# A change to a kernel

A Trainium2 kernel in Tile for eight cores. Each change is traced through the code before it is run; then its result is given, and at the end why.

## The inputs

From the reference program:

~~~python
kernel_name = 'mk_sandwich_d1_jaxref_r4_60825c'
~~~

The reference program's inputs, by name, type and shape, before any split over the cores:

~~~text
L0_attn_hidden_states: bfloat16 [4, 1024, 512]
L0_attn_Wq: bfloat16 [2048, 512]
L0_attn_bq: bfloat16 [2048]
L0_attn_Wk: bfloat16 [512, 512]
L0_attn_bk: bfloat16 [512]
L0_attn_Wv: bfloat16 [512, 512]
L0_attn_bv: bfloat16 [512]
L0_attn_Wo: bfloat16 [512, 2048]
L0_ffn_gate_w: bfloat16 [32, 512]
L0_ffn_bias_corr: bfloat16 [32]
L0_ffn_up_w: bfloat16 [32, 256, 512]
L0_ffn_down_w: bfloat16 [32, 512, 256]
L0_ffn_shared_up_w: bfloat16 [1024, 512]
L0_ffn_shared_down_w: bfloat16 [512, 1024]
~~~

## The kernel

This version passes the check below. Lines that stand in the diff are not repeated here, as marked.

~~~python
import contextlib
import numpy as np
import concourse.bass as bass
import concourse.tile as tile
from concourse import mybir
from concourse.libnrt import PhysicalAddress, get_dma_mask_from_physical, logical_to_physical_core_id
F = mybir.dt.float32
B = mybir.dt.bfloat16
U32 = mybir.dt.uint32
A = mybir.AluOpType
AF = mybir.ActivationFunctionType
X = mybir.AxisListType.X
PSUM = bass.MemoryType.PSUM
POOL = mybir.EngineType.Pool
GROUPS = [list(range(8))]
PAD = -(2.0 ** 99)
HIT = -(2.0 ** 100)
def input_shard_spec():
    c8 = ("core_a", "core_b", "hbm")
    return {
        "L0_attn_hidden_states": (("core_a", "core_b"), "hbm", None),
        "L0_attn_Wq": (c8, None),
        "L0_attn_Wo": (None, c8),
        "L0_ffn_up_w": (c8, None, None),
        "L0_ffn_down_w": (c8, None, None),
        "L0_ffn_shared_up_w": (c8, None),
        "L0_ffn_shared_down_w": (None, c8),
    }
def _phys(arm, rank):
    return logical_to_physical_core_id(arm.logical - arm.logical % 8 + rank)
def _mask(arm, src, dst):
    return get_dma_mask_from_physical(_phys(arm, src), _phys(arm, dst))
def _send(cc, arm, dst_rank, out_ap, in_ap, sem):
    pa = PhysicalAddress.from_phys(_phys(arm, dst_rank))
    cc.remote_dma(out_ap, in_ap, remote_sem=sem, pid=pa.pnc, routing_id=pa.rid,
                  dma_engine_mask=_mask(arm, arm.logical % 8, dst_rank))
def _constants():
    p = np.arange(128)
    e, rt = p // 32, p % 32
    c = {}
    c["ident"] = np.eye(128)
    c["tri"] = (p[:, None] <= p[None, :])
    same = e[:, None] == e[None, :]
    c["pre"] = same & (rt[:, None] < rt[None, :])
    c["inc"] = same & (rt[:, None] <= rt[None, :])
    c["iota"] = np.tile(np.arange(256)[None, :], (128, 1))
    c["row"] = np.stack([512 * (rt // 4) + 256 * (rt % 4 // 2), rt % 2], 1)
    cb = np.concatenate([np.asarray(v, np.float32) for v in c.values()], 1)
    cols, off = {}, 0
    for k, v in c.items():
        cols[k] = (off, v.shape[1])
        off += v.shape[1]
    f = {}
    f["slot"] = p[:, None] + 128 * np.arange(2)[None, :]
    f["trash"] = 3840.0 + p[:, None] + 128 * (np.arange(8)[None, :] % 2)
    cf = np.concatenate([np.asarray(v, np.float32) for v in f.values()], 1)
    off = 0
    for k, v in f.items():
        cols[k] = (off, v.shape[1])
        off += v.shape[1]
    return cb, cf, cols
def kernel(tc, ins, outs):
    import ml_dtypes
    nc = tc.nc
    V = nc.vector
    i = {k[3:]: v[tuple(slice(None) for _ in v.shape)] for k, v in ins.items()}
    out = outs[0][:, :, :]
    xin = i["attn_hidden_states"]
    cb_, cf_, ccol = _constants()
    ctb = nc.inline_tensor(cb_.astype(ml_dtypes.bfloat16), name="ctb")
    ctf = nc.inline_tensor(cf_, name="ctf")
    xg = nc.dram_tensor("xg", [4096, 512], B)
    dense = nc.dram_tensor("dense", [4096 + 256, 512], B)
    with contextlib.ExitStack() as st:
        sb = st.enter_context(tc.tile_pool(name="sb", bufs=1))
        wk = st.enter_context(tc.tile_pool(name="wk", bufs=2))
        ps = st.enter_context(tc.tile_pool(name="ps", bufs=1, space=PSUM))
        def trp():
            return ps.tile([128, 8, 128], B, name="tr", tag="mm", bufs=4)
        def mmp(shape):
            return ps.tile(shape, F, name="mm", tag="mm", bufs=4)
        def pair(which):
            return ps.tile([128, 2, 512], F, name="pr" + which, tag="pr" + which)
        def after(dma, ins):
            tc.add_manual_dep(dma.ins, ins.ins.name,
                              mybir.DependencyInfo(mybir.DependencyClass.Sync, mybir.DependencyReason.DATA),
                              reason="the send takes the DMA engines first")
        def transpose8(blocks, dst, eng):
            tp = trp()
            for n, b_ in enumerate(blocks):
                nc.tensor.transpose(tp[:, n, :], b_, ident)
            n = len(blocks)
            if eng == "a":
                nc.scalar.copy(dst, tp[:, 0:n, :])
            else:
                V.tensor_copy(dst, tp[:, 0:n, :])
        nc.scalar.preload_act_table_set("natural_log_exp_and_others")
# ... lines 98 to 108 stand in the diff
        la = nc.scalar.dma_start
# ... lines 110 to 133 stand in the diff
            return (csf if name in ("slot", "trash") else cst)[:, o:o + n]
        ident = C("ident")
        iota = C("iota")
        ones = sb.tile([128, 128], B, name="ones")
        V.memset(ones[:], 1.0)
        def const(v, name):
            t_ = sb.tile([128, 1], F, name=name)
            V.memset(t_[:], v)
            return t_
        eps5, eps6, neg1 = const(1e-5, "eps5"), const(1e-6, "eps6"), const(-1.0, "neg1")
        def ln_stats(src, name):
            s6 = wk.tile([128, 6], F, name=name + "6", tag="s6")
            V.bn_stats(s6[:], src)
            mv = wk.tile([128, 2], F, name=name + "mv", tag="mv")
            V.bn_aggr(mv[:], s6[:])
            rs = wk.tile([128, 1], F, name=name + "rs", tag="rs")
            nc.scalar.activation(rs[:], mv[:, 1:2], AF.Ln, bias=eps5[:])
# ... lines 151 to 157 stand in the diff
            transpose8([xn[:, t, cc * 128:cc * 128 + 128] for cc in range(4)],
                       xnT[:, :, t * 128:t * 128 + 128], "a")
# ... lines 160 to 180 stand in the diff
                transpose8([wkvn[:, n, j, cc * 128:cc * 128 + 128] for cc in (2 * a, 2 * a + 1) for j in range(4)],
                           wT[:, 2 * a:2 * a + 2, :], "av"[a])
        gwp = trp()
        for cc in range(4):
            nc.tensor.transpose(gwp[:, cc, 0:32], gwn[:, cc * 128:cc * 128 + 128], ident[0:32, 0:32])
        gwT = sb.tile([128, 4, 32], B, name="gwT")
        V.tensor_copy(gwT[:], gwp[:, 0:4, 0:32])
        bvp = mmp([128, 512])
        nc.tensor.matmul(bvp[:], lhsT=ones[0:1, :], rhs=brow[0:1, 512:1024], start=True, stop=True)
        bvb = sb.tile([128, 4, 128], F, name="bvb")
        nc.scalar.copy(bvb[:].rearrange("p g e -> p (g e)"), bvp[:])
        sk = sb.tile([128, 4, 512], B, name="sk", tag="S")
        vx = sb.tile([128, 4, 4, 129], B, name="vx", tag="T")
        nc.gpsimd.memset(vx[:, :, :, 128:129], 1.0)
        for t in range(4):
            kp = mmp([128, 512])
            for cc in range(4):
                nc.tensor.matmul(kp[:], lhsT=xnT[:, cc, t * 128:t * 128 + 128], rhs=wkT[:, cc, :], start=cc == 0, stop=False)
            nc.tensor.matmul(kp[:], lhsT=ones[0:2, :], rhs=brow[:, 0:512], start=False, stop=True)
            ek = wk.tile([128, 512], B, name="ek", tag="em")
            nc.scalar.activation(ek[:], kp[:], AF.Exp, bias=neg1[:])
            V.scalar_tensor_tensor(out=sk[:, t, :], in0=ek[:], scalar=1.0, in1=kp[:], op0=A.min, op1=A.max)
            vp = mmp([128, 512])
            for cc in range(4):
                nc.tensor.matmul(vp[:], lhsT=xnT[:, cc, t * 128:t * 128 + 128], rhs=wvT[:, cc, :], start=cc == 0, stop=cc == 3)
            V.tensor_tensor(vx[:, t, :, 0:128], vp[:].rearrange("p (g e) -> p g e", g=4), bvb[:], A.add)
        kvs = sb.tile([128, 516], B, name="kvs")
        for g2 in range(2):
            kvp = mmp([128, 2, 129])
            for gg in range(2):
                g = g2 * 2 + gg
                for t in range(4):
                    nc.tensor.matmul(kvp[:, gg, :], lhsT=sk[:, t, g * 128:g * 128 + 128], rhs=vx[:, t, g, :], start=t == 0, stop=t == 3)
            if g2:
                V.tensor_copy(kvs[:, g2 * 258:g2 * 258 + 258], kvp[:].rearrange("p g e -> p (g e)"))
            else:
                nc.scalar.copy(kvs[:, g2 * 258:g2 * 258 + 258], kvp[:].rearrange("p g e -> p (g e)"))
        kvr = sb.tile([128, 516], B, name="kvr")
        with tc.collective(replica_groups=GROUPS, shared_outs=[kvr[:]], sems=1, stream="kv") as cc_:
            (s0,) = cc_.sems
            for arm in tc.SwitchCoreId([POOL], n=128):
# ... lines 222 to 256 stand in the diff
        bq1 = sb.tile([128, 16], F, name="bq1")
        V.tensor_copy(bq[:], bqp[:, 0, 0:16])
        V.tensor_scalar(bq1[:], bq[:], 1.0, None, A.add)
        kv = sb.tile([128, 4, 129], B, name="kv")
        ksb = sb.tile([128, 4, 128], B, name="ksb")
        def qhead(h):
            qp = mmp([128, 512])
            for cc in range(4):
                nc.tensor.matmul(qp[:], lhsT=wqT[:, h, cc, :], rhs=xnT[:, cc, :], start=cc == 0, stop=cc == 3)
            eq = wk.tile([128, 512], B, name="eq", tag="eq", bufs=3)
            nc.scalar.activation(eq[:], qp[:], AF.Exp, bias=bq[:, h:h + 1])
            em = wk.tile([128, 512], B, name="em", tag="em")
            V.tensor_scalar(em[:], eq[:], 1.0, None, A.min)
            V.scalar_tensor_tensor(out=sqT[:, h, :], in0=qp[:], scalar=bq1[:, h:h + 1], in1=em[:], op0=A.add, op1=A.max)
        rr = {}
        def norm(j):
            np_ = pair("n")
            for a in range(2):
                nc.tensor.matmul(np_[:, a, :], lhsT=ksb[:, j // 2, :], rhs=sqT[:, 2 * j + a, :], start=True, stop=True)
            r = rr[j] = wk.tile([128, 2, 512], F, name="r", tag="r")
            nc.scalar.activation(r[:], np_[:], AF.Ln, bias=eps6[:])
            nc.scalar.activation(r[:], r[:], AF.Exp, scale=-1.0)
        def attend(j):
            ap_ = pair("a")
# ... lines 281 to 287 stand in the diff
                V.tensor_copy(ksb[:], kv[:, :, 128:129].broadcast_to([128, 4, 128]))
            if j < 8:
                qhead(2 * j)
                qhead(2 * j + 1)
            if AHEAD <= j < 8 + AHEAD:
                norm(j - AHEAD)
            if j > AHEAD:
                attend(j - AHEAD - 1)
        gbp = mmp([128, 2, 32])
        nc.tensor.matmul(gbp[:, 0, :], lhsT=ones[0:1, :], rhs=gbr[:], start=True, stop=True)
        for cc in range(4):
            nc.tensor.matmul(gbp[:, 1, :], lhsT=ones[:], rhs=gwT[:, cc, :], start=cc == 0, stop=cc == 3)
        gbg = sb.tile([128, 2, 32], F, name="gbg")
        V.tensor_copy(gbg[:], gbp[:])
        gb, gsum = gbg[:, 0, :], gbg[:, 1, :]
# ... lines 303 to 314 stand in the diff
        wall = sb.tile([128, 32, 4], B, name="wall")
        gsp = sb.tile([128, 4, 12], F, name="gsp")
        mkp = sb.tile([128, 4, 36], F, name="mkp")
        m8 = sb.tile([128, 2, 4, 8], F, name="m8")
        nc.gpsimd.memset(gsp[:], PAD)
        nc.gpsimd.memset(mkp[:], PAD)
        cs = sb.tile([128, 4], F, name="cs")
        xgp = xg[:, :].rearrange("(r h p b) c -> h r p (b c)", r=8, h=2, b=2)
        zps = {}
        def proj(t):
            zps[t] = pair("na"[t % 2])
            for h in range(16):
                at = sqT[:, h, t * 128:t * 128 + 128]
# ... lines 328 to 398 stand in the diff
        cw = sb.tile([128, 2, 128], B, name="cw")
        V.tensor_copy(cw[:], cwp[:])
        win = sb.tile([128, 2, 128], B, name="win")
        with tc.collective(replica_groups=GROUPS, shared_outs=[win[:]], sems=1, stream="wt") as cc_:
            (s0,) = cc_.sems
# ... lines 404 to 409 stand in the diff
        nc.tensor.matmul(cpp[:, 1:2], lhsT=C("inc"), rhs=cin[:, 127:128], start=True, stop=True)
        cpi = sb.tile([128, 2], F, name="cpi")
        V.tensor_copy(cpi[:], cpp[:])
        oa = sb.tile([128, 256], B, name="oa")
        oh = sb.tile([128, 256], B, name="oh")
        cpb = sb.tile([128, 128], B, name="cpb")
        nc.scalar.activation(cpb[:], ones[:], AF.Copy, scale=cpi[:, 0:1])
        V.tensor_scalar(oa[:], iota, cpi[:, 1:2], None, A.is_ge)
        V.scalar_tensor_tensor(out=oh[:], in0=iota, scalar=cpi[:, 0:1], in1=oa[:], op0=A.is_ge, op1=A.subtract)
# ... lines 419 to 425 stand in the diff
        for s in range(8):
            l_, pr = ohs(s)
            gp = mmp([128, 130])
            tp_ = (pr.start, 0)
            nc.tensor.matmul(gp[:, 0:128], lhsT=l_, rhs=cin[pr, :], start=True, stop=False, tile_position=tp_)
            nc.tensor.matmul(gp[:, 0:128], lhsT=l_, rhs=cpb[pr, :], start=False, stop=True, tile_position=tp_)
            nc.tensor.matmul(gp[:, 128:130], lhsT=l_, rhs=C("row")[pr, :], start=True, stop=True, tile_position=tp_)
            j1 = wk.tile([128, 128], B, name="j1", tag="j1")
            V.tensor_scalar(j1[:], gp[:, 0:128], C("slot")[:, s % 2:s % 2 + 1], 0.0, A.is_le, A.add, accum_out=il[:, s:s + 1])
            V.tensor_scalar(rowf[:, s:s + 1], il[:, s:s + 1], 2.0, gp[:, 128:129], A.mult, A.add)
# ... lines 436 to 508 stand in the diff
                    nc.tensor.matmul(sp, lhsT=ident, rhs=part[:, t // 2, r_, (t % 2) * 512:(t % 2) * 512 + 512], start=False, stop=r_ == 7)
# ... lines 510 to 526 stand in the diff
~~~

## The check

Each version is built for the chip and then run in the instruction-level simulator with its race detector on. The run must end, and the outputs must be finite and agree with the reference within bounds. A version can fail by a data race, a semaphore race, a deadlock, NaN or inf, wrong values, a read of memory that it has not written, or a refusal by the build. The simulator fills memory that was never written with NaN and refuses most reads of bytes that still belong to an earlier tile. Tile gives a tile its slot at its first write; tiles of one tag take their slots in the order in which the code first writes them, while other ready work may be reordered; a deadlock over slots is found when the kernel is built.

## Change 1, to the kernel above

~~~diff
--- before.py
+++ after.py
@@ -98,11 +98,19 @@
         x = sb.tile([128, 4, 512], B, name="x")
         cst = sb.tile([128, cb_.shape[1]], B, name="cst")
         csf = sb.tile([128, cf_.shape[1]], F, name="csf")
-        wqn = sb.tile([128, 2, 512], B, name="wqn")
-        wkvn = sb.tile([128, 2, 4, 512], B, name="wkvn", tag="XE")
-        won = sb.tile([128, 4, 256], B, name="won")
-        sun = sb.tile([128, 512], B, name="sun")
-        sdn = sb.tile([128, 4, 128], B, name="sdn")
+        early = sb.tile([128, 16384], B, name="early", tag="FIN")
+        def part_of(o, cnt, pat=None, **kw):
+            ap = early[:, o:o + cnt]
+            return ap.rearrange(pat, **kw) if pat else ap
+        xnT = part_of(0, 2048, "p (a f) -> p a f", a=4)
+        wkvn = part_of(2048, 4096, "p (n a f) -> p n a f", n=2, a=4)
+        wkv = part_of(6144, 4096, "p (n a f) -> p n a f", n=2, a=4)
+        wqs = part_of(10240, 1024)
+        won = part_of(11264, 1024, "p (a f) -> p a f", a=4)
+        sun = part_of(12288, 512)
+        sdn = part_of(12800, 512, "p (a f) -> p a f", a=4)
+        wqn = part_of(13312, 1024, "p (a f) -> p a f", a=2)
+        xT = part_of(14336, 2048, "p (t a f) -> p t a f", t=4, a=4)
         eun = sb.tile([128, 4, 2, 512], B, name="eun", tag="HS")
         edn = sb.tile([128, 4, 4, 256], B, name="edn", tag="YE")
         ld = nc.sync.dma_start
@@ -110,24 +118,24 @@
         for t in range(4):
             ld(out=x[:, t, :], in_=xin[0, t * 128:(t + 1) * 128, :])
         la(out=cst[:], in_=ctb[:])
-        la(out=wqn[:], in_=i["attn_Wq"].rearrange("(h p) c -> p h c", p=128))
+        la(out=wqn, in_=i["attn_Wq"].rearrange("(h p) c -> p h c", p=128))
+        gwn = sb.tile([32, 512], B, name="gwn")
+        la(out=gwn[:], in_=i["ffn_gate_w"])
         ld(out=wkvn[:, 0], in_=i["attn_Wk"].rearrange("(j p) c -> p j c", p=128))
         ld(out=wkvn[:, 1], in_=i["attn_Wv"].rearrange("(j p) c -> p j c", p=128))
         brow = sb.tile([2, 1024], B, name="brow")
         nc.gpsimd.memset(brow[:, 0:512], 1.0)
         bqn = sb.tile([16, 128], B, name="bqn")
         gbr = sb.tile([1, 32], B, name="gbr")
-        gwn = sb.tile([32, 512], B, name="gwn")
         nc.gpsimd.dma_start(out=brow[0:1, 0:512], in_=i["attn_bk"].unsqueeze(0))
         nc.gpsimd.dma_start(out=brow[0:1, 512:1024], in_=i["attn_bv"].unsqueeze(0))
-        nc.gpsimd.dma_start(out=gwn[:], in_=i["ffn_gate_w"])
-        ld(out=won[:], in_=i["attn_Wo"].rearrange("(o p) e -> p o e", p=128))
-        ld(out=sun[:], in_=i["ffn_shared_up_w"])
-        ld(out=sdn[:], in_=i["ffn_shared_down_w"].rearrange("(o p) e -> p o e", p=128))
+        ld(out=won, in_=i["attn_Wo"].rearrange("(o p) e -> p o e", p=128))
+        ld(out=sun, in_=i["ffn_shared_up_w"])
+        ld(out=sdn, in_=i["ffn_shared_down_w"].rearrange("(o p) e -> p o e", p=128))
         nc.gpsimd.dma_start(out=bqn[:], in_=i["attn_bq"].rearrange("(h d) -> h d", d=128))
         nc.gpsimd.dma_start(out=gbr[:], in_=i["ffn_bias_corr"].unsqueeze(0))
         nc.gpsimd.dma_start(out=csf[:], in_=ctf[:])
-        zero = sb.tile([128, 1088], B, name="zero")
+        zero = sb.tile([128, 544], B, name="zero")
         nc.gpsimd.memset(zero[:], 0.0)
         def C(name):
             o, n = ccol[name]
@@ -151,7 +159,6 @@
             nc.scalar.activation(rs[:], rs[:], AF.Exp, scale=-0.5)
             return mv, rs
         xn = sb.tile([128, 4, 512], B, name="xn", tag="N")
-        xnT = sb.tile([128, 4, 512], B, name="xnT")
         def ln1(t):
             mv, rs = ln_stats(x[:, t, :], f"l1{t}")
             V.tensor_scalar(xn[:, t, :], x[:, t, :], mv[:, 0:1], rs[:], A.subtract, A.mult)
@@ -160,21 +167,21 @@
         big = sb.tile([128, 16384], B, name="big", tag="BIG")
         sqT = big[:, 0:8192].rearrange("p (h f) -> p h f", h=16)
         wqT = big[:, 8192:16384].rearrange("p (h c f) -> p h c f", h=16, c=4)
-        wqs = sb.tile([128, 1024], B, name="wqs")
+        for t in range(4):
+            transpose8([x[:, t, cc * 128:cc * 128 + 128] for cc in range(4)], xT[:, t], "a")
         ln1(0)
         transpose8([wqn[:, h, cc * 128:cc * 128 + 128] for h in range(2) for cc in range(4)],
-                   wqs[:].rearrange("p (h f) -> p h f", f=128), "v")
+                   wqs.rearrange("p (h f) -> p h f", f=128), "v")
         wqd = big[:, 8192:16384].rearrange("p (r f) -> p r f", r=8)
         with tc.collective(replica_groups=GROUPS, shared_outs=[wqd], sems=1, stream="wq") as cc_:
             (s0,) = cc_.sems
-            inc = cc_.remote_dma_broadcast_einops(wqd, wqs[:], remote_sem=s0, repeat="R p f -> S p R f")
+            inc = cc_.remote_dma_broadcast_einops(wqd, wqs, remote_sem=s0, repeat="R p f -> S p R f")
             wq_sent = cc_.last_trigger
             cc_.wait_inc(s0, inc, acquire=[wqd])
         after(ld(out=eun[:], in_=i["ffn_up_w"].rearrange("e (h p) d -> p e h d", p=128)), wq_sent)
         after(ld(out=edn[:], in_=i["ffn_down_w"].rearrange("e (o p) h -> p e o h", p=128)), wq_sent)
         for t in range(1, 4):
             ln1(t)
-        wkv = sb.tile([128, 2, 4, 512], B, name="wkv", tag="X1")
         wkT, wvT = wkv[:, 0], wkv[:, 1]
         for n, wT in ((0, wkT), (1, wvT)):
             for a in range(2):
@@ -222,35 +229,41 @@
                 r_ = arm.logical % 8
                 _send(cc_, arm, r_ ^ 1, kvr[:], kvs[:], s0)
                 cc_.wait_inc(s0, _mask(arm, r_ ^ 1, r_).bit_count(), acquire=[kvr[:]])
-        wst = sb.tile([128, 8, 2176], B, name="wst")
-        wos = sb.tile([128, 2176], B, name="wos")
+        wst = sb.tile([128, 8, 1152], B, name="wst", tag="WO")
+        sst = sb.tile([128, 8, 1024], B, name="sst")
+        wos = sb.tile([128, 1152], B, name="wos")
+        sos = sb.tile([128, 1024], B, name="sos")
         transpose8([won[:, ob, h * 128:h * 128 + 128] for h in range(2) for ob in range(4)],
                    wos[:, 0:1024].rearrange("p (h f) -> p h f", f=128), "v")
         transpose8([sun[:, cc * 128:cc * 128 + 128] for cc in range(4)] + [sdn[:, ob, :] for ob in range(4)],
-                   wos[:, 1024:2048].rearrange("p (h f) -> p h f", f=128), "a")
+                   sos[:].rearrange("p (h f) -> p h f", f=128), "a")
         wgp = mmp([128, 2, 32])
         for h in range(2):
             for ob in range(4):
                 nc.tensor.matmul(wgp[:, h, :], lhsT=won[:, ob, h * 128:h * 128 + 128], rhs=gwT[:, ob, :], start=ob == 0, stop=ob == 3)
-        wgo = wos[:, 2048:2176].rearrange("p (h a f) -> p h a f", h=2, a=2)
+        wgo = wos[:, 1024:1152].rearrange("p (h a f) -> p h a f", h=2, a=2)
         V.tensor_copy(wgo[:, :, 0, :], wgp[:])
         V.tensor_tensor(wgo[:, :, 1, :], wgp[:], wgo[:, :, 0, :], A.subtract)
         with tc.collective(replica_groups=GROUPS, shared_outs=[wst[:]], sems=1, stream="wo") as cc_:
             (s0,) = cc_.sems
             inc = cc_.remote_dma_broadcast_einops(wst[:], wos[:], remote_sem=s0, repeat="R p f -> S p R f")
+            cc_.wait_inc(s0, inc, acquire=[wst[:]])
+        with tc.collective(replica_groups=GROUPS, shared_outs=[sst[:]], sems=1, stream="sh") as cc_:
+            (s0,) = cc_.sems
+            inc = cc_.remote_dma_broadcast_einops(sst[:], sos[:], remote_sem=s0, repeat="R p f -> S p R f")
             wo_sent = cc_.last_trigger
-            cc_.wait_inc(s0, inc, acquire=[wst[:]])
-        dflat = dense[:, :].rearrange("(a b) c -> a (b c)", b=34).rearrange("a (n f) -> a n f", n=16)
+            cc_.wait_inc(s0, inc, acquire=[sst[:]])
+        dflat = dense[:, :].rearrange("(a b) c -> a (b c)", b=34).rearrange("a (n f) -> a n f", n=32)
         for n in range(4):
-            after(ld(out=dflat[:, 4 * n:4 * n + 4, :], in_=zero[:].unsqueeze(1).broadcast_to([128, 4, 1088])), wo_sent)
+            after(ld(out=dflat[:, 8 * n:8 * n + 8, :], in_=zero[:].unsqueeze(1).broadcast_to([128, 8, 544])), wo_sent)
         def woT(h):
             return wst[:, h // 2, (h % 2) * 512:(h % 2) * 512 + 512]
         def wg(h):
-            return wst[:, h // 2, 2048 + (h % 2) * 64:2048 + (h % 2) * 64 + 64]
+            return wst[:, h // 2, 1024 + (h % 2) * 64:1024 + (h % 2) * 64 + 64]
         def suT(hb, cc):
-            return wst[:, hb, 1024 + cc * 128:1024 + cc * 128 + 128]
+            return sst[:, hb, cc * 128:cc * 128 + 128]
         def sdT(hb):
-            return wst[:, hb, 1536:2048]
+            return sst[:, hb, 512:1024]
         bqp = trp()
         nc.tensor.transpose(bqp[:, 0, 0:16], bqn[:], ident[0:16, 0:16])
         bq = sb.tile([128, 16], F, name="bq")
@@ -281,7 +294,7 @@
             for a in range(2):
                 nc.tensor.matmul(ap_[:, a, :], lhsT=kv[:, j // 2, 0:128], rhs=sqT[:, 2 * j + a, :], start=True, stop=True)
             V.tensor_tensor(sqT[:, 2 * j:2 * j + 2, :], ap_[:], rr[j][:], A.mult)
-        AHEAD = 2
+        AHEAD = 1
         for j in range(8 + AHEAD + 1):
             if j == AHEAD:
                 V.tensor_tensor(kv[:].rearrange("p g e -> p (g e)"), kvs[:], kvr[:], A.add)
@@ -303,12 +316,10 @@
         lxp = mmp([128, 4, 32])
         lx = sb.tile([128, 4, 32], F, name="lx")
         for t in range(4):
-            xT = wk.tile([128, 4, 128], B, name="xT", tag="xT")
-            transpose8([x[:, t, cc * 128:cc * 128 + 128] for cc in range(4)], xT[:], "a")
             for cc in range(4):
-                nc.tensor.matmul(lxp[:, t, :], lhsT=xT[:, cc, :], rhs=gwT[:, cc, :], start=cc == 0, stop=cc == 3)
+                nc.tensor.matmul(lxp[:, t, :], lhsT=xT[:, t, cc, :], rhs=gwT[:, cc, :], start=cc == 0, stop=cc == 3)
         V.tensor_copy(lx[:], lxp[:])
-        x1 = sb.tile([128, 4, 512], F, name="x1", tag="X1")
+        x1 = sb.tile([128, 4, 512], F, name="x1")
         x1n = sb.tile([128, 4, 512], B, name="x1n", tag="S")
         x1T = sb.tile([128, 4, 512], B, name="x1T", tag="T")
         mall = sb.tile([128, 32, 4], B, name="mall")
@@ -328,71 +339,158 @@
                 nc.tensor.matmul(zps[t][:, 0, :], lhsT=at, rhs=woT(h), start=h == 0, stop=h == 15)
                 last = nc.tensor.matmul(zps[t][:, 1, 0:64], lhsT=at, rhs=wg(h), start=h == 0, stop=h == 15)
             return last
-        def post(t):
+        def norms(t):
             zp, lz = zps[t][:, 0, :], zps[t][:, 1, 0:64]
-            mv, rs = ln_stats(zp, f"l2{t}")
             u = x1[:, t, :]
+            st_ = {}
+            def stats(src, k):
+                s6 = wk.tile([128, 6], F, name=f"s6{k}{t}", tag="s6")
+                V.bn_stats(s6[:], src)
+                yield
+                mv = wk.tile([128, 2], F, name=f"mv{k}{t}", tag="mv" + k)
+                V.bn_aggr(mv[:], s6[:])
+                rs = wk.tile([128, 1], F, name=f"rs{k}{t}", tag="rs" + k)
+                nc.scalar.activation(rs[:], mv[:, 1:2], AF.Ln, bias=eps5[:])
+                nc.scalar.activation(rs[:], rs[:], AF.Exp, scale=-0.5)
+                st_[k] = mv, rs
+                yield
+            yield from stats(zp, "a")
+            mv, rs = st_["a"]
             V.scalar_tensor_tensor(out=u, in0=zp, scalar=rs[:], in1=x[:, t, :], op0=A.mult, op1=A.add)
-            mv2, rs2 = ln_stats(u, f"l3{t}")
+            yield
+            yield from stats(u, "b")
+            mv2, rs2 = st_["b"]
             lg = wk.tile([128, 32], F, name="lg", tag="lg")
             V.scalar_tensor_tensor(out=lg[:], in0=lz[:, 0:32], scalar=rs[:], in1=lx[:, t, :], op0=A.mult, op1=A.add)
+            yield
             V.scalar_tensor_tensor(out=lg[:], in0=lz[:, 32:64], scalar=rs[:], in1=lg[:], op0=A.mult, op1=A.add)
+            yield
             V.scalar_tensor_tensor(out=lg[:], in0=gsum, scalar=mv2[:, 0:1], in1=lg[:], op0=A.mult, op1=A.subtract)
-            ex = wk.tile([128, 32], F, name="ex", tag="ex")
-            nc.scalar.activation(ex[:], lg[:], AF.Exp, scale=rs2[:])
+            nc.scalar.activation(exs[:, t, :], lg[:], AF.Exp, scale=rs2[:])
+            yield
             nr = wk.tile([128, 1], F, name="nr", tag="nr")
             V.scalar_tensor_tensor(out=nr[:], in0=mv2[:, 0:1], scalar=-1.0, in1=rs2[:], op0=A.mult, op1=A.mult)
             nc.scalar.activation(x1n[:, t, :], u, AF.Identity, scale=rs2[:], bias=nr[:])
+            yield
             V.tensor_tensor(cs[:, t:t + 1], mv[:, 0:1], rs[:], A.mult)
+            yield
+        def route(t):
+            ex = exs[:, t, :]
             sc = wk.tile([128, 32], F, name="sc", tag="sc")
-            V.tensor_scalar(ex[:], ex[:], 1.0, None, A.add)
-            V.reciprocal(sc[:], ex[:])
+            V.tensor_scalar(ex, ex, 1.0, None, A.add)
+            yield
+            V.reciprocal(sc[:], ex)
+            yield
             scc = wk.tile([128, 32], F, name="scc", tag="scc")
             V.tensor_tensor(scc[:], sc[:], gb, A.add)
+            yield
             v4 = scc[:].rearrange("p (g k) -> p g k", k=4)
             mx = wk.tile([128, 8, 2], F, name="mx", tag="mx")
             sm = wk.tile([128, 8, 2], F, name="sm", tag="sm")
             V.tensor_tensor(mx[:], v4[:, :, 0:2], v4[:, :, 2:4], A.max)
             V.tensor_tensor(sm[:], v4[:, :, 0:2], v4[:, :, 2:4], A.add)
+            yield
             ga = wk.tile([128, 8], F, name="ga", tag="ga")
             gm = wk.tile([128, 8], F, name="gm", tag="gm")
             V.tensor_tensor(ga[:], mx[:, :, 0], mx[:, :, 1], A.add)
             V.tensor_tensor(gm[:], sm[:, :, 0], sm[:, :, 1], A.max)
+            yield
             V.tensor_tensor(gsp[:, t, 0:8], ga[:], gm[:], A.max)
+            yield
             V.max(m8[:, 0, t, :], gsp[:, t, :])
+            yield
             V.memset(m8[:, 0, t, 4:8], PAD)
+            yield
             gr = wk.tile([128, 12], F, name="gr", tag="gr")
             V.match_replace(gr[:], m8[:, 0, t, :], gsp[:, t, :], HIT)
+            yield
             V.scalar_tensor_tensor(out=mkp[:, t, 0:32].rearrange("p (g k) -> p g k", k=4),
                                    in0=gr[:, 0:8].unsqueeze(2).broadcast_to([128, 8, 4]), scalar=HIT,
                                    in1=v4, op0=A.is_equal, op1=A.mult)
+            yield
             V.max(m8[:, 1, t, :], mkp[:, t, :])
+            yield
             V.memset(m8[:, 1, t, 4:8], PAD)
+            yield
             mr = wk.tile([128, 36], F, name="mr", tag="mr")
             V.match_replace(mr[:], m8[:, 1, t, :], mkp[:, t, :], HIT)
+            yield
             w = wk.tile([128, 32], F, name="w", tag="w")
             ss = wk.tile([128, 2], F, name="ss", tag="ss")
             V.scalar_tensor_tensor(out=w[:], in0=mr[:, 0:32], scalar=HIT, in1=sc[:], op0=A.is_equal, op1=A.mult, accum_out=ss[:, 0:1])
             V.tensor_scalar(mall[:, :, t], mr[:, 0:32], HIT, None, A.is_equal)
+            yield
             V.tensor_scalar(ss[:, 0:1], ss[:, 0:1], 1e-20, None, A.add)
+            yield
             V.reciprocal(ss[:, 1:2], ss[:, 0:1])
-            return V.tensor_scalar(wall[:, :, t], w[:], ss[:, 1:2], 2.5, A.mult, A.mult)
+            yield
+            V.tensor_scalar(wall[:, :, t], w[:], ss[:, 1:2], 2.5, A.mult, A.mult)
+            yield
+        def together(*gens):
+            gens = list(gens)
+            while gens:
+                for g in list(gens):
+                    if next(g, gens) is gens:
+                        gens.remove(g)
         def spread(a):
             with tc.collective(replica_groups=GROUPS, shared_outs=[xg[:, :]], sems=1, stream=f"xg{a}") as cc_:
                 (s0,) = cc_.sems
                 inc = cc_.remote_dma_broadcast_einops(xgp[a], x1n[:, 2 * a:2 * a + 2, :].rearrange("p t c -> p (t c)"), remote_sem=s0,
                                                       repeat="R p f -> S R p f", exact_deps=True)
                 cc_.wait_inc(s0, inc, acquire=[xgp[a]])
+        exs = sb.tile([128, 4, 32], F, name="exs")
+        euT = sb.tile([128, 4, 2, 4, 128], B, name="euT")
+        edT = sb.tile([128, 4, 2, 512], B, name="edT")
+        xx = sb.tile([128, 8192], B, name="xx", tag="WO")
+        xe = xx[:, 0:4096].rearrange("p (s f) -> p s f", s=8)
+        xeT = xx[:, 4096:8192].rearrange("p (e c f) -> p e c f", e=4, c=4)
+        hs = sb.tile([128, 8, 512], B, name="hs", tag="HS")
+        def blocks(n):
+            e = n // 2
+            tp = trp()
+            if n % 2 == 0:
+                src = [eun[:, e, hb, cc * 128:cc * 128 + 128] for hb in range(2) for cc in range(4)]
+                dst = euT[:, e, :, :, :].rearrange("p h c f -> p (h c) f")
+            else:
+                src = [edn[:, e, ob, hb * 128:hb * 128 + 128] for hb in range(2) for ob in range(4)]
+                dst = edT[:, e, :, :].rearrange("p h (o f) -> p (h o) f", f=128)
+            for k, b_ in enumerate(src):
+                nc.tensor.transpose(tp[:, k, :], b_, ident)
+            return lambda: nc.scalar.copy(dst, tp[:])
+        def share_up(hb):
+            up = mmp([128, 512])
+            for cc in range(4):
+                nc.tensor.matmul(up[:], lhsT=suT(hb, cc), rhs=x1T[:, cc, :], start=cc == 0, stop=cc == 3)
+            rl = wk.tile([128, 512], B, name="rl2", tag="em")
+            nc.scalar.activation(rl[:], up[:], AF.Relu)
+            V.scalar_tensor_tensor(out=hs[:, hb, :], in0=up[:], scalar=0.0, in1=rl[:], op0=A.max, op1=A.mult)
+        st.enter_context(tc.manual_schedule(engines={mybir.EngineType.PE, mybir.EngineType.Activation, mybir.EngineType.DVE}))
         proj(0)
         proj(1)
-        post(0)
+        together(norms(0))
         proj(2)
-        post(1)
+        together(norms(1), route(0))
         spread(0)
-        last_proj = proj(3)
-        post(2)
-        last_route = post(3)
+        proj(3)
+        together(norms(2), route(1))
+        cp_ = [blocks(n) for n in range(4)]
+        n3, r2 = norms(3), route(2)
+        for _ in range(3):
+            next(n3)
+            next(r2)
+        cp_[0]()
+        together(n3, r2)
         spread(1)
+        cp_[1]()
+        cp_.append(blocks(4))
+        cp_[2]()
+        cp_.append(blocks(5))
+        cp_[3]()
+        cp_.append(blocks(6))
+        cp_[4]()
+        cp_.append(blocks(7))
+        cp_[5]()
+        together(route(3))
         cwp = mmp([128, 2, 128])
         nc.tensor.matmul(cwp[:, 0, :], lhsT=mall[:].rearrange("p e t -> p (e t)"), rhs=C("tri"), start=True, stop=True)
         nc.tensor.matmul(cwp[:, 1, :], lhsT=wall[:].rearrange("p e t -> p (e t)"), rhs=ident, start=True, stop=True)
@@ -404,6 +502,10 @@
             inc = cc_.remote_dma_broadcast_einops(win[:].rearrange("p a f -> p (a f)"), cw[:].rearrange("p a f -> p (a f)"), remote_sem=s0,
                                                   rearrange="R (S e t) f -> S (e R t) f", sizes=dict(e=4, t=4))
             cc_.wait_inc(s0, inc, acquire=[win[:]])
+        cp_[6]()
+        cp_[7]()
+        for t in range(4):
+            transpose8([x1n[:, t, cc * 128:cc * 128 + 128] for cc in range(4)], x1T[:, :, t * 128:t * 128 + 128], "a")
         cin, wsl = win[:, 0, :], win[:, 1, :]
         cpp = mmp([128, 2])
         nc.tensor.matmul(cpp[:, 0:1], lhsT=C("pre"), rhs=cin[:, 127:128], start=True, stop=True)
@@ -419,7 +521,6 @@
         il = sb.tile([128, 8], F, name="il")
         rowf = sb.tile([128, 8], F, name="rowf")
         gidx = sb.tile([128, 8], U32, name="gidx")
-        xe = sb.tile([128, 8, 512], B, name="xe", tag="XE")
         def ohs(s):
             e, hf = s // 2, s % 2
             return oh[32 * e:32 * e + 32, hf * 128:hf * 128 + 128], slice(32 * e, 32 * e + 32)
@@ -436,73 +537,83 @@
             V.tensor_tensor(gidx[:, s:s + 1], rowf[:, s:s + 1], gp[:, 129:130], A.add)
             nc.gpsimd.indirect_dma_start(out=xe[:, s, :], out_offset=None, in_=xg[:, :],
                                          in_offset=bass.IndirectOffsetOnAxis(ap=gidx[:, s:s + 1], axis=0))
+        share_up(0)
+        share_up(1)
         ws = sb.tile([128, 8], F, name="ws")
-        for s in range(8):
-            l_, pr = ohs(s)
-            gq = mmp([128, 128])
-            nc.tensor.matmul(gq[:], lhsT=l_, rhs=wsl[pr, :], start=True, stop=True, tile_position=(pr.start, 0))
-            j2 = wk.tile([128, 128], F, name="j2", tag="j2")
-            V.scalar_tensor_tensor(out=j2[:], in0=iota[:, 0:128], scalar=il[:, s:s + 1], in1=gq[:], op0=A.is_equal, op1=A.mult, accum_out=ws[:, s:s + 1])
+        for e in range(4):
+            gq = mmp([128, 2, 128])
+            for hf in range(2):
+                s = 2 * e + hf
+                l_, pr = ohs(s)
+                nc.tensor.matmul(gq[:, hf, :], lhsT=l_, rhs=wsl[pr, :], start=True, stop=True, tile_position=(pr.start, 0))
+                j2 = wk.tile([128, 128], F, name="j2", tag="j2")
+                V.scalar_tensor_tensor(out=j2[:], in0=iota[:, 0:128], scalar=il[:, s:s + 1], in1=gq[:, hf, :], op0=A.is_equal, op1=A.mult, accum_out=ws[:, s:s + 1])
         inv = sb.tile([128, 8], F, name="inv")
         sidx = sb.tile([128, 8], U32, name="sidx")
         V.tensor_scalar(inv[:], il[:], 128.0, None, A.is_ge)
         V.tensor_tensor(inv[:], inv[:], C("trash"), A.mult)
         V.tensor_tensor(sidx[:], inv[:], gidx[:], A.add)
-        euT = sb.tile([128, 4, 2, 4, 128], B, name="euT")
-        edT = sb.tile([128, 4, 2, 512], B, name="edT")
-        with tc.issue_after(last_proj.ins):
-            for e in range(4):
-                transpose8([eun[:, e, hb, cc * 128:cc * 128 + 128] for hb in range(2) for cc in range(4)],
-                           euT[:, e, :, :, :].rearrange("p h c f -> p (h c) f"), "a")
-                transpose8([edn[:, e, ob, hb * 128:hb * 128 + 128] for hb in range(2) for ob in range(4)],
-                           edT[:, e, :, :].rearrange("p h (o f) -> p (h o) f", f=128), "a")
-        xeT = sb.tile([128, 4, 4, 256], B, name="xeT")
-        ht = sb.tile([128, 4, 2, 256], B, name="ht")
+        share_up(2)
+        ht = sb.tile([128, 4, 2, 256], B, name="ht", tag="N")
         ye = sb.tile([128, 8, 512], B, name="ye", tag="YE")
-        for e in range(4):
+        def fetch(e):
             for hf in range(2):
                 transpose8([xe[:, e * 2 + hf, cc * 128:cc * 128 + 128] for cc in range(4)],
                            xeT[:, e, :, hf * 128:hf * 128 + 128], "va"[hf])
+        def up_e(e):
             hp = mmp([128, 2, 256])
             for hb in range(2):
                 for cc in range(4):
                     nc.tensor.matmul(hp[:, hb, :], lhsT=euT[:, e, hb, cc, :], rhs=xeT[:, e, cc, :], start=cc == 0, stop=cc == 3)
-            rl = wk.tile([128, 2, 256], B, name="rl", tag="rl")
+            rl = wk.tile([128, 2, 256], B, name="rl", tag="em")
             nc.scalar.activation(rl[:], hp[:], AF.Relu)
             V.scalar_tensor_tensor(out=ht[:, e, :, :], in0=hp[:], scalar=0.0, in1=rl[:], op0=A.max, op1=A.mult)
+        def down_e(e):
+            yp = pair("na"[e % 2])
+            first = None
             for hf in range(2):
                 s = e * 2 + hf
-                yp = mmp([128, 512])
                 for hb in range(2):
-                    nc.tensor.matmul(yp[:], lhsT=ht[:, e, hb, hf * 128:hf * 128 + 128], rhs=edT[:, e, hb, :], start=hb == 0, stop=hb == 1)
-                nc.scalar.activation(ye[:, s, :], yp[:], AF.Copy, scale=ws[:, s:s + 1])
-                nc.gpsimd.indirect_dma_start(out=dense[:, :], out_offset=bass.IndirectOffsetOnAxis(ap=sidx[:, s:s + 1], axis=0),
-                                             in_=ye[:, s, :], in_offset=None, compute_op=A.add)
+                    nc.tensor.matmul(yp[:, hf, :], lhsT=ht[:, e, hb, hf * 128:hf * 128 + 128], rhs=edT[:, e, hb, :], start=hb == 0, stop=hb == 1)
+                nc.scalar.activation(ye[:, s, :], yp[:, hf, :], AF.Copy, scale=ws[:, s:s + 1])
+                sc_ = nc.gpsimd.indirect_dma_start(out=dense[:, :], out_offset=bass.IndirectOffsetOnAxis(ap=sidx[:, s:s + 1], axis=0),
+                                                   in_=ye[:, s, :], in_offset=None, compute_op=A.add)
+                if hf:
+                    tc.declare_no_dep(sc_.ins, first.ins, reason="the two halves of an expert hold different tokens")
+                first = sc_
+        fetch(0)
+        share_up(3)
+        up_e(0)
+        fetch(1)
+        share_up(4)
+        up_e(1)
+        down_e(0)
+        fetch(2)
+        share_up(5)
+        up_e(2)
+        down_e(1)
+        fetch(3)
+        share_up(6)
+        up_e(3)
+        down_e(2)
+        share_up(7)
+        down_e(3)
+        spp = [pair("n"), pair("a")]
+        sps = []
+        for t in range(4):
+            sp = spp[t // 2][:, t % 2, :]
+            for hb in range(8):
+                nc.tensor.matmul(sp, lhsT=hs[:, hb, t * 128:t * 128 + 128], rhs=sdT(hb), start=hb == 0, stop=False)
+            sps.append(sp)
         part = sb.tile([128, 2, 8, 1024], B, name="part", tag="BIG")
         dv = dense[0:4096, :].rearrange("(s h p b) c -> h s p (b c)", s=8, h=2, b=2)
         with tc.collective(replica_groups=GROUPS, shared_outs=[part[:]], sems=2, stream="rs") as cc_:
             for a in range(2):
                 inc = cc_.remote_dma_broadcast_einops(part[:, a], dv[a], remote_sem=cc_.sems[a], rearrange="R S p f -> S p R f")
                 cc_.wait_inc(cc_.sems[a], inc, acquire=[part[:, a]])
-        for t in range(4):
-            transpose8([x1n[:, t, cc * 128:cc * 128 + 128] for cc in range(4)], x1T[:, :, t * 128:t * 128 + 128], "a")
-        hs = sb.tile([128, 8, 512], B, name="hs", tag="HS")
-        for hb in range(8):
-            up = mmp([128, 512])
-            for cc in range(4):
-                nc.tensor.matmul(up[:], lhsT=suT(hb, cc), rhs=x1T[:, cc, :], start=cc == 0, stop=cc == 3)
-            rl = wk.tile([128, 512], B, name="rl2", tag="rl")
-            nc.scalar.activation(rl[:], up[:], AF.Relu)
-            nc.gpsimd.tensor_tensor(hs[:, hb, :], rl[:], rl[:], A.mult)
-        sps = []
-        spp = [pair("n"), pair("a")]
-        for t in range(4):
-            sp = spp[t // 2][:, t % 2, :]
-            for hb in range(8):
-                nc.tensor.matmul(sp, lhsT=hs[:, hb, t * 128:t * 128 + 128], rhs=sdT(hb), start=hb == 0, stop=False)
-            sps.append(sp)
+        fin = sb.tile([128, 8, 2048], B, name="fin", tag="FIN")
         ov = out.rearrange("b s c -> (b s) c").rearrange("(r t p) c -> t p r c", t=4, p=128)
-        with tc.collective(replica_groups=GROUPS, shared_outs=[wst[:, 1:8, 0:2048]], sems=4, stream="out") as cc_:
+        with tc.collective(replica_groups=GROUPS, shared_outs=[fin[:, 1:8, :]], sems=4, stream="out") as cc_:
             for t in range(4):
                 sp = sps[t]
                 for r_ in range(8):
@@ -510,17 +621,17 @@
                 mv, rs = ln_stats(sp, f"l4{t}")
                 nm = wk.tile([128, 1], F, name="nm", tag="nm")
                 V.tensor_tensor(nm[:], mv[:, 0:1], rs[:], A.mult)
+                zz = wk.tile([128, 512], F, name="zz", tag="r")
+                V.scalar_tensor_tensor(out=zz[:], in0=sp, scalar=rs[:], in1=x1[:, t, :], op0=A.mult, op1=A.add)
                 V.scalar_tensor_tensor(out=nm[:], in0=nm[:], scalar=-1.0, in1=cs[:, t:t + 1], op0=A.mult, op1=A.subtract)
-                zz = wk.tile([128, 512], F, name="zz", tag="zz")
-                V.scalar_tensor_tensor(out=zz[:], in0=sp, scalar=rs[:], in1=x1[:, t, :], op0=A.mult, op1=A.add)
                 cols = slice(t * 512, t * 512 + 512)
-                nc.scalar.activation(wst[:, 0, cols], zz[:], AF.Identity, bias=nm[:])
+                nc.scalar.activation(fin[:, 0, cols], zz[:], AF.Identity, bias=nm[:])
                 for arm in tc.SwitchCoreId([POOL], n=128):
                     r_ = arm.logical % 8
                     if r_:
-                        _send(cc_, arm, 0, wst[:, r_, cols], wst[:, 0, cols], cc_.sems[t])
+                        _send(cc_, arm, 0, fin[:, r_, cols], fin[:, 0, cols], cc_.sems[t])
                     else:
                         if t == 0:
-                            cc_.wait_entry_barrier(synchronizes=[wst[:, 1:8, 0:2048]])
-                        cc_.wait_inc(cc_.sems[t], sum(_mask(arm, k, 0).bit_count() for k in range(1, 8)), acquire=[wst[:, 1:8, cols]])
-                nc.sync.dma_start(out=ov[t], in_=wst[:, :, cols])
+                            cc_.wait_entry_barrier(synchronizes=[fin[:, 1:8, :]])
+                        cc_.wait_inc(cc_.sems[t], sum(_mask(arm, k, 0).bit_count() for k in range(1, 8)), acquire=[fin[:, 1:8, cols]])
+                nc.sync.dma_start(out=ov[t], in_=fin[:, :, cols])
~~~

### Trace

1. Hunks in the diff's order.
 - Loads: `early` [128, 16384] bf16, tag "FIN", replaces `wqn`, `wkvn`, `won`, `sun`, `sdn`, `xnT`, `wkv`, `wqs`, and gains `xT`. `gwn` moves to the scalar queue; `zero` is halved.
 - The `xT` transposes move ahead of `ln1(0)`.
 - `wst` splits into `wst` (tag "WO") and `sst`, with a new collective "sh"; `dflat` is cut into 32 pieces.
 - `AHEAD` goes from 2 to 1; `x1` loses tag "X1".
 - `post` becomes generators `norms` and `route`; `manual_schedule` covers PE, Activation and DVE; expert transposes become `blocks`; `share_up` moves earlier and its square moves to DVE.
 - `xx` takes tag "WO"; `ht` takes "N"; `gq` holds two halves; `down_e` uses pair banks and `declare_no_dep`.
 - `fin` (tag "FIN") replaces `wst` as the output landing buffer.

2. Do the pieces of `early` overlap? The offsets are 0, 2048, 6144, 10240, 11264, 12288, 12800, 13312 and 14336. The lengths are 2048, 4096, 4096, 1024, 1024, 512, 512, 1024 and 2048. Each piece ends where the next begins, and the last ends at 16384. Every piece has a writer before its reader: loads for `wkvn`, `won`, `sun`, `sdn`, `wqn`, and `transpose8` for `xT`, `wqs`, `wkv`, `xnT`.

3. Is the `dense` zeroing complete? 4352·512/128 = 17408 = 32·544 per partition, and four DMAs cover eight pieces each.

4. Do the split weights index rightly? `wos` has 1024 + 128 = 1152 columns, and `wg` starts at 1024. `sos` holds four `sun` blocks then four `sdn` blocks, so `suT` at cc·128 and `sdT` at 512:1024 match. Each collective has its own semaphore and `wait_inc`.

5. Space, roughly, per partition. FIN 32 KiB, BIG 32 KiB, WO 18 KiB, `sst` 16 KiB; HS, YE, `euT`, `edT` and `x1` at 8 KiB each; the other `sb` tiles about 38 KiB; the `wk` slots about 17 KiB. The sum is near 193 KiB, against the roughly 208 KiB that the Trainium skill's SBUF page calls usable. PSUM stays at four "mm" banks plus two pairs, eight in all.

6. `AHEAD = 1`: does tag "r" (two slots) block? At j=2 `norm(1)` writes the second slot, then `attend(0)` reads the first. At j=3 `norm(2)` needs the first, already read. At j=9 only `attend(7)` remains. `ksb` is set at j=1 before `norm(0)`. No cycle.

7. Can the fixed order deadlock over "mm"? `blocks(0)` to `blocks(3)` take all four slots before any copy.
 - `blocks(4)` needs the slot of block 0, whose `cp_[0]()` stands earlier. `blocks(5)` follows `cp_[1]()`, `blocks(6)` follows `cp_[2]()`, `blocks(7)` follows `cp_[3]()`.
 - `cwp` reuses block 4's slot after `cp_[4]()`. The four `x1n` transposes need blocks 5, 6 and 7 and `cwp`; `cp_[5]`, `cp_[6]`, `cp_[7]` and the copy into `cw` all come first.
 
 The gp loop, `share_up`, `gq`, `fetch` and `up_e` each consume their bank within a few lines.

8. Pairs: `proj(2)` reuses "n" after `together(norms(0))`, and `proj(3)` reuses "a" after `norms(1)`. `down_e(0)` to `down_e(3)` alternate n, a, n, a, and `spp` follows once the ye copies have read them. Each yp half and each `sp` fills a whole bank, so a `start=True` clears no open group.

9. Generators: `together` removes a generator when `next(g, gens) is gens`, and the yields return None. `route(t)` reads `exs[:, t, :]`, which `norms(t)` writes; `route(3)` comes after `n3` is exhausted. `spread(0)` needs rows 0 and 1 of `x1n`, both finished by then. `hs` is now formed by a DVE op with one PSUM tensor input and one SBUF input, which is legal.

10. `gq`: both halves use the same row tile (`pr.start`) and disjoint columns. The second `start=True` clears bits only, and no accumulation is open.

11. Tag "WO": `xx` is first written by the gather into `xe`, which needs `wst` released. The last `wst` reads are in `proj(3)`, and no remote core writes `wst` later. Tag "HS": `eun` is last read by `blocks(6)`, ahead of the first `share_up`. Tag "N": `xn` is long dead at `up_e(0)`. These close on code order.

12. `declare_no_dep(sc_.ins, first.ins)`: can the halves hit one row? Valid slots of one expert are distinct tokens. An empty slot has a zero one-hot, so il = 128, gidx = 256, and sidx = 4096 + p + 128·(s%2), distinct over both halves. The DMA page warns of lost accumulates only on the same bytes, and there are none. Expert e+1's scatter must follow both halves of e; whether the builder keeps the edge to the first half once one edge is dropped is not printed. This stays a moderate doubt.

13. Output buffer: who writes `fin[:, 1:8, cols]` on each core? The writers are `nc.scalar.activation(fin[:, 0, cols], ...)` on every core, which covers row 0, and `_send(cc_, arm, 0, fin[:, r_, cols], ...)`, whose destination rank is always 0. Core 0 therefore receives rows 1 to 7, guarded by `wait_inc` on `cc_.sems[t]`. On core 3, row 0 is written locally, row 3 goes to core 0's memory, and nothing arrives.

14. Who reads it? `nc.sync.dma_start(out=ov[t], in_=fin[:, :, cols])` stands outside the `SwitchCoreId` arms, so every core reads rows 0 to 7. At t=0 core 3 reads columns 0:512 of rows 1 to 7, none written on that core as `fin`; at t=3 columns 1536:2048 likewise. The arm for `r_` nonzero holds no acquire.

15. What lies there? Before the change these were `wst[:, 1:8, 0:2048]`, filled on every core by the "wo" broadcast and belonging to that same tile, so the pointless read on cores 1 to 7 was defined. Now the slot previously held `early`. Row 1, columns 0:512 are `early` 2048:2560, which is `wkvn`. The bytes are finite, since step 2 found every part of `early` written, so they would pass a plain NaN test. They still belong to the earlier tile, and the check refuses such a read.

16. Could anything transfer those bytes on cores 1 to 7? `shared_outs=[fin[:, 1:8, :]]` names them but moves no data. `wait_entry_barrier` and `wait_inc` run only in core 0's arm. The only local write is row 0. No printed line closes it.

17. Weighing: slots, banks, shapes and the fixed order all close. The scatter pair in step 12 is a possible race that rests on unseen edge handling. The read in step 14 happens on seven cores under every schedule, on bytes last written as `early`. The remaining doubt is whether the simulator tracks the takeover by bytes written or by the slot's release alone; in the latter case the finite leftovers go unnoticed. The forecast is a refused read of stale tile bytes at the output DMA on a core other than 0.

Verdict before the run: it reads memory that it has not written, or goes out of bounds (chance of passing: 42 in 100).

### Result

The version read memory that it had not written, or went out of bounds.

~~~text
concourse.bass_interp.WorkerFailure: Worker process crashed during simulation: 2 (exit code 1), 4 (exit code 1), 6 (exit code 1), 7 (exit code 1), 8 (exit code 1)
Worker 2 raised RuntimeError: Attempt to read data for sbuf tensor fin_1846 (id: 224) accessed memory that's potentially conflicting with
- early_107 (line 101, id: 9)
(The other workers' errors are in this exception's `raised`, and on stderr.)
~~~

## Trying a fix

Steps 14 and 15 found it: fin_1846 (id 224) takes the slot of early_107 (id 9), and worker 2 reads leftover bytes there in rows 1 to 7. A repair needs defined bytes on every core; a view of the fully written `early` supplies them.

~~~diff
--- before.py
+++ after.py
@@ -612,5 +612,5 @@
                 inc = cc_.remote_dma_broadcast_einops(part[:, a], dv[a], remote_sem=cc_.sems[a], rearrange="R S p f -> S p R f")
                 cc_.wait_inc(cc_.sems[a], inc, acquire=[part[:, a]])
-        fin = sb.tile([128, 8, 2048], B, name="fin", tag="FIN")
+        fin = part_of(0, 16384, "p (r f) -> p r f", r=8)
         ov = out.rearrange("b s c -> (b s) c").rearrange("(r t p) c -> t p r c", t=4, p=128)
         with tc.collective(replica_groups=GROUPS, shared_outs=[fin[:, 1:8, :]], sems=4, stream="out") as cc_:
~~~

The output DMA then reads finite bytes of its own tile, all written as step 2 counts, as it did with `wst` before. Space does not grow. The new risk is order: row 0 and the arriving rows must wait for the earlier reads of `early`, now tracked by bytes and not by slot release. The scatter pair of step 12 could still race, but the run reached the output reads without naming it, so a pass is likely. Chance of passing: 82 in 100.

The patched version passed the check.

The run confirms that a view of `early` makes the read legal for the check; the patched version was not run on a chip. It only quiets the check: cores 1 to 7 still store leftovers. It gives up `fin` as a tile of its own. The cause's "needs defined bytes on every core" is too narrow: storing only what each core holds, in the arms, is another place to mend, untried here.

## Why change 1 failed

The rule comes from the check: most reads of bytes that still belong to an earlier tile are refused, finite or not, and the output DMA's read is one of them. Before the change, the "wo" broadcast filled `wst[:, 1:8, 0:2048]` on every core under the same tile. By the code only the checker objects: core 0's rows 1 to 7 come from the sends and its row 0 from its own activation.

The trace in hindsight. The forecast was right, and by the real cause. Steps 13 to 16 decided it, and they hold.

The result settles the doubt in step 17: the slot's release alone does not make the old bytes readable under the new tile. The five listed workers fit seven failing cores without showing all seven.

Step 12 rested on unseen edge handling. The patched version keeps `declare_no_dep` and passes with the race detector on, so that doubt did not fail there. Step 5's total is rounded; the failing version did build, so space was not the fault.

To carry over. When a landing buffer is moved to a fresh tile, list for each core who writes every byte that an unconditional later read covers, including cores that receive nothing.
